# Tail of the fused GNN and MoE kernel: final layer norm spread over Vector, Pool and Scalar, new tile split, last tile stored directly

A Trainium2 kernel in raw Bass, reviewed for correctness before it was run.

## The reference

~~~python
import numpy as np
import jax
import jax.numpy as jnp
def _softmax(x, axis=-1):
    return jax.nn.softmax(x, axis=axis)
def _gelu(x):
    return jax.nn.gelu(x, approximate=True)
def _silu(x):
    return jax.nn.silu(x)
def _sigmoid(x):
    return jax.nn.sigmoid(x)
def _layernorm(x, axis=-1, eps=1e-05):
    m = jnp.mean(x, axis=axis, keepdims=True)
    v = jnp.var(x, axis=axis, keepdims=True)
    return (x - m) / jnp.sqrt(v + eps)
def _scatter_add(tgt, idx, src, axis=0):
    return tgt.at[idx].add(src)
def _segment_sum(src, seg, n):
    return jax.ops.segment_sum(src, seg, n)
kernel_name = 'mk_gnn_ffn_d1_gnn_r32_4f9da9'
def setup_inputs(seed: int=0):
    np.random.seed(seed)
    _w = jnp.asarray
    def _rec_inputs():
        import jax
        import jax.numpy as jnp
        _gk = jax.random.key(seed)
        x = -0.0003713 + 1 * jax.random.normal(jax.random.fold_in(_gk, 1), (3125, 256), jnp.float32)
        _s = jax.random.randint(jax.random.fold_in(_gk, 2), (25000,), 0, 3125, jnp.int32)
        _d = jax.random.randint(jax.random.fold_in(_gk, 3), (25000,), 0, 3125, jnp.int32)
        _loop = jnp.arange(3125, dtype=jnp.int32)
        src = jnp.concatenate([_s, _d, _loop])
        dst = jnp.concatenate([_d, _s, _loop])
        _o = jnp.argsort(dst, stable=True)
        src = src[_o]
        dst = dst[_o]
        return (x, src, dst)
    x, src, dst = _rec_inputs()
    def _L0_gnn_setup():
        import jax, jax.numpy as jnp
        import numpy as np
        N_NODES = 50000
        N_EDGES = 25000
        D_IN = 256
        D_OUT = 256
        key = jax.random.key(seed)
        k_feat, k_src, k_dst, k_ws, k_wn, k_b = jax.random.split(key, 6)
        feat = jax.random.normal(k_feat, (N_NODES, D_IN), dtype=jnp.float32)
        src = jax.random.randint(k_src, (N_EDGES,), 0, N_NODES)
        dst = jax.random.randint(k_dst, (N_EDGES,), 0, N_NODES)
        scale = 1.0 / np.sqrt(D_IN)
        W_self = jax.random.normal(k_ws, (D_IN, D_OUT), dtype=jnp.float32) * scale
        W_neigh = jax.random.normal(k_wn, (D_IN, D_OUT), dtype=jnp.float32) * scale
        b = jnp.zeros((D_OUT,), dtype=jnp.float32)
        return {'feat': feat, 'W_self': W_self, 'W_neigh': W_neigh, 'b': b, 'src': src, 'dst': dst}
    _L0_gnn_all = _L0_gnn_setup()
    _L0_gnn_in = {k: v for k, v in _L0_gnn_all.items() if k in ('W_self', 'W_neigh', 'b')}
    del _L0_gnn_all
    def _L0_ffn_setup():
        import jax, jax.numpy as jnp
        import numpy as np
        B, S, H, F, E, K = (8, 128, 256, 512, 16, 2)
        EPS = 1e-05
        key = jax.random.key(seed)
        ks = jax.random.split(key, 9)
        sc = 0.02
        return {'x': jax.random.normal(ks[0], (B, S, H), dtype=jnp.float32), 'gate_w': jax.random.normal(ks[1], (H, E), dtype=jnp.float32) * sc, 'gate_b': jnp.zeros((E,), dtype=jnp.float32), 'w1': jax.random.normal(ks[2], (E, H, F), dtype=jnp.float32) * sc, 'b1': jnp.zeros((E, F), dtype=jnp.float32), 'w2': jax.random.normal(ks[3], (E, F, H), dtype=jnp.float32) * sc, 'b2': jnp.zeros((E, H), dtype=jnp.float32), 'gamma': jnp.ones((H,), dtype=jnp.float32), 'beta': jnp.zeros((H,), dtype=jnp.float32)}
    _L0_ffn_all = _L0_ffn_setup()
    _L0_ffn_in = {k: v for k, v in _L0_ffn_all.items() if k in ('gate_w', 'gate_b', 'w1', 'b1', 'w2', 'b2', 'gamma', 'beta')}
    del _L0_ffn_all
    return {'x': x, 'src': src, 'dst': dst, 'L0_gnn_W_self': _L0_gnn_in['W_self'], 'L0_gnn_W_neigh': _L0_gnn_in['W_neigh'], 'L0_gnn_b': _L0_gnn_in['b'], 'L0_ffn_gate_w': _L0_ffn_in['gate_w'], 'L0_ffn_gate_b': _L0_ffn_in['gate_b'], 'L0_ffn_w1': _L0_ffn_in['w1'], 'L0_ffn_b1': _L0_ffn_in['b1'], 'L0_ffn_w2': _L0_ffn_in['w2'], 'L0_ffn_b2': _L0_ffn_in['b2'], 'L0_ffn_gamma': _L0_ffn_in['gamma'], 'L0_ffn_beta': _L0_ffn_in['beta']}
def reference(x, src, dst, L0_gnn_W_self, L0_gnn_W_neigh, L0_gnn_b, L0_ffn_gate_w, L0_ffn_gate_b, L0_ffn_w1, L0_ffn_b1, L0_ffn_w2, L0_ffn_b2, L0_ffn_gamma, L0_ffn_beta):
    import jax
    import jax.numpy as jnp
    def _L0_gnn_ref(feat, W_self, W_neigh, b, src, dst):
        import jax, jax.numpy as jnp
        import numpy as np
        N_NODES = 50000
        N_EDGES = 25000
        D_IN = 256
        D_OUT = 256
        n = feat.shape[0]
        msg = feat[src]
        agg = jax.ops.segment_sum(msg, dst, num_segments=n)
        deg = jax.ops.segment_sum(jnp.ones_like(dst, dtype=feat.dtype), dst, num_segments=n)
        h_neigh = agg / jnp.maximum(deg, 1.0)[:, None]
        out = feat @ W_self + h_neigh @ W_neigh + b
        return out
    def _L0_ffn_ref(x, gate_w, gate_b, w1, b1, w2, b2, gamma, beta):
        import jax, jax.numpy as jnp
        import numpy as np
        B, S, H, F, E, K = (8, 128, 256, 512, 16, 2)
        EPS = 1e-05
        gate_logits = x @ gate_w + gate_b
        topk_vals, topk_idx = jax.lax.top_k(gate_logits, K)
        topk_w = jax.nn.softmax(topk_vals, axis=-1)
        h = jax.nn.relu(jnp.einsum('bsh,ehf->bsef', x, w1) + b1)
        expert_out = jnp.einsum('bsef,efh->bseh', h, w2) + b2
        sel = jnp.take_along_axis(expert_out, topk_idx[:, :, :, None], axis=2)
        moe = jnp.sum(topk_w[..., None] * sel, axis=2)
        y = x + moe
        mu = jnp.mean(y, axis=-1, keepdims=True)
        var = jnp.var(y, axis=-1, keepdims=True)
        return (y - mu) / jnp.sqrt(var + EPS) * gamma + beta
    x = x + _L0_gnn_ref(_layernorm(x, axis=-1), L0_gnn_W_self, L0_gnn_W_neigh, L0_gnn_b, src, dst)
    x = x + _L0_ffn_ref(_layernorm(x, axis=-1)[None], L0_ffn_gate_w, L0_ffn_gate_b, L0_ffn_w1, L0_ffn_b1, L0_ffn_w2, L0_ffn_b2, L0_ffn_gamma, L0_ffn_beta)[0]
    return x
_drawn_inputs = setup_inputs
def setup_inputs(seed=0):
    import zlib
    import numpy as np
    out = dict(_drawn_inputs(seed))
    spreads = {'L0_gnn_b': (0.0, 0.1),
     'L0_ffn_gate_b': (0.0, 0.286),
     'L0_ffn_b1': (0.0, 0.8),
     'L0_ffn_b2': (0.0, 0.269),
     'L0_ffn_gamma': (1.0, 0.2),
     'L0_ffn_beta': (0.0, 0.1)}
    factors = {}
    for name, (base, spread) in spreads.items():
        noise = np.random.default_rng([zlib.crc32(name.encode()), seed]).standard_normal(out[name].shape)
        drawn = base * np.exp(spread * noise) if base else spread * noise
        out[name] = jnp.asarray(drawn.astype(out[name].dtype))
    for name, factor in factors.items():
        out[name] = (out[name] * factor).astype(out[name].dtype)
    return out
~~~

## The kernel before

This version passed the check below.

Parts that the change does not touch are left out, as marked.

~~~python
import concourse.bass as bass
from concourse import mybir
from contextlib import ExitStack
N = 3125
D = 256
E = 53125
NEXP = 16
F = 512
EPS = 1e-5
P = 128
KC = D // P
FC = F // P
BT = 125
NB = N // BT
GB = 5
NG = NB // GB
GT = GB * BT
ET = -(-E // P)
TPR = 8
ER = ET // TPR
ETP = ET + 8
QT = 4
QR = 4
RING = QT * QR
SLOT = 2 * D + 16
NIT = ET // RING
LAG = 2
AGGW = N + P
FAR = 1.0e6
NWIN = -(-N // P)
WSS = 16.0
WS1 = 16.0
WS2 = 64.0
NITEM = NEXP + (2 * N - NEXP) // P
SKIP = 1 << 20
ARENA = 8176
NTHR = -(-N // P)
FETCH_AHEAD = 6
PRO = [3, 6, 7, 6, 3]
PRO_AT = [sum(PRO[:c]) for c in range(len(PRO) + 1)]
NPRO = len(PRO)
LASTROW = E - (ER - 1) * TPR * P
PADS = TPR * P - LASTROW
RSTEPS = 13
TAIL = [4, 6, 6, 6, 3]
TAIL_AT = [sum(TAIL[:q]) for q in range(len(TAIL) + 1)]
NT = len(TAIL)
PIECES = [(b, min(b + 2, TAIL_AT[q + 1])) for q in range(NT) for b in range(TAIL_AT[q], TAIL_AT[q + 1], 2)]
GK = NEXP + 1
PSPLIT = 112
def build(nc, x, src, dst, w_self, w_neigh, gnn_b, gate_w, gate_b, w1, b1, w2, b2, gamma, beta, out):
    f32, f16, i32, u32 = mybir.dt.float32, mybir.dt.float16, mybir.dt.int32, mybir.dt.uint32
    ALU = mybir.AluOpType
    ACT = mybir.ActivationFunctionType
    AX = mybir.AxisListType
    ctx = ExitStack()
    with ctx:
        def sb(name, shape, dt=f32):
            return ctx.enter_context(nc.sbuf_tensor(name, shape, dt))
        def sem(name):
            return ctx.enter_context(nc.semaphore(name))
        def dram(name, shape, dt=f32):
            return nc.dram_tensor(name, shape, dt, kind="Internal").ap()
        h_tab = dram("h_tab", [N, 2 * D], f16)
        xh_tab = dram("xh_tab", [N, 2 * D], f16)
        z_tab = dram("z_tab", [2 * N, D])
        W1 = sb("W1", [P, NEXP, 2, KC, F], f16)
        W2 = sb("W2", [P, NEXP, 2, FC, D], f16)
        AGG = sb("AGG", [P, KC + 1, AGGW])
        ident = sb("ident", [P, P])
        ident16 = sb("ident16", [P, P], f16)
        iotap = sb("iotap", [P, 1])
        iota16 = sb("iota16", [P, P], f16)
        ones16 = sb("ones16", [P, P], f16)
        bias_one = sb("bias_one", [33, BT], f16)
        lower16 = sb("lower16", [BT, BT], f16)
        ws = sb("ws", [P, 2, KC, D], f16)
        wn = sb("wn", [P, KC, D])
        gw = sb("gw", [P, KC, NEXP])
        brow = sb("brow", [33, D], f16)
        gb_b = sb("gb_b", [BT, NEXP])
        beta_b = sb("beta_b", [BT, D])
        b1T = sb("b1T", [P, NEXP * FC])
        need = sb("need", [1, ER + 1])
        lg = sb("lg", [BT, NEXP])
        m8 = sb("m8", [BT, 8])
        i8 = sb("i8", [BT, 8], u32)
        val = sb("val", [BT, NB, 2])
        idxf = sb("idxf", [BT, NB, 2])
        items = sb("items", [1, NITEM + 4], i32)
        tok_of = sb("tok_of", [P, NITEM + 4], i32)
# ... lines 92 to 102 left out
        X = pro[0:BT, 0:NB * D].rearrange("p (b d) -> p b d", d=D)
        H = pro[0:BT, NB * D:2 * NB * D].rearrange("p (b d) -> p b d", d=D)
# ... lines 105 to 107 left out
        L = TPR * P
# ... lines 109 to 154 left out
        BK = NB * 2
        CH = BK // NG
# ... lines 157 to 159 left out
        AFTER_GT = N + 1
# ... lines 161 to 201 left out
        WPLACE = 2 * KC * F + 4 * FC * D
# ... lines 203 to 207 left out
        XB_EARLY = part(TAIL_AT[2] * D).rearrange("p (b d) -> p b d", d=D)
        w1_f = W1[:, :, :, :, :].rearrange("p e s c f -> p (e s c f)").bitcast(f32)
        w2_f = W2[:, :, :, :, :].rearrange("p e s c f -> p (e s c f)").bitcast(f32)
        XB_LATE = w1_f[:, 0:(NB - TAIL_AT[2]) * D].rearrange("p (b d) -> p b d", d=D)
        Y = w1_f[:, NB * D:2 * NB * D].rearrange("p (b d) -> p b d", d=D)
        Z = w2_f[:, 0:NB * 2 * D].rearrange("p (b k d) -> p b k d", k=2, d=D)
        a = AFTER_GT
        diag = agg_f[0:BT, a:a + NB * BT].rearrange("p (b t) -> p b t", t=BT)
        a += NB * BT
        gT = agg_f[0:96, a:a + NB * (P // 2)].bitcast(f16).rearrange("p (b t) -> p b t", t=P)
        assert a + NB * (P // 2) <= AFTER_GT + WPLACE
        at[0] = 0
        TM = max(TAIL)
        stats3 = part(TM * 6).rearrange("p (b s) -> p b s", s=6)
        mv3 = [part(TM * 2)[0:BT, :].rearrange("p (b s) -> p b s", s=2) for _ in range(2)]
        rstd3 = [part(TM)[0:BT, :] for _ in range(2)]
        nmr3 = [part(TM)[0:BT, :] for _ in range(2)]
        tmp3 = [part(TM)[0:BT, :] for _ in range(2)]
        def xb(lo, hi):
            early = TAIL_AT[2]
            return XB_EARLY[0:BT, lo:hi, :] if hi <= early else XB_LATE[0:BT, lo - early:hi - early, :]
        PS = ctx.enter_context(nc.psum_tensor("PS", [P, 8, 512], f32))
        p_node = [PS[:, b, 0:D + 1] for b in range(2)]
        p_agg = [PS[:, 2 + b, 0:(KC + 1) * P].rearrange("p (k c) -> p k c", c=P) for b in range(2)]
        p_hT = PS[:, 6, 0:KC * P].bitcast(f16).rearrange("p (a k t) -> p a k t", a=2, k=KC)
        p_xT = PS[:, 5, 0:KC * P].rearrange("p (k t) -> p k t", t=P)
        p_x1 = PS[0:BT, 7, 0:D]
        p_lg = PS[0:BT, 4, 0:NEXP]
        p_pos = PS[0:BT, 0, 0:NEXP * NB]
# ... lines 237 to 339 left out
        w2_copied = sem("w2_copied")
        l1_done = sem("l1_done")
        relu_done = sem("relu_done")
        hi_split = sem("hi_split")
        h_split = sem("h_split")
        l2_done = sem("l2_done")
        yo_ready = sem("yo_ready")
        yo_out = [sem(f"yo_out{s}") for s in range(4)]
        xb_loaded = [sem(f"xb_loaded{q}") for q in range(NT)]
        z_loaded = [sem(f"z_loaded{q}") for q in range(NT)]
        p_made = sem("p_made")
        summed = sem("summed")
        stats_made = sem("stats_made")
        normed = sem("normed")
        out_ready = sem("out_ready")
        out_stored = sem("out_stored")
        out_b = out.rearrange("(b p) d -> p b d", p=BT)
        z_b = z_tab.rearrange("(b p k) d -> p b k d", p=BT, k=2)
        HALVES = [slice(0, PSPLIT), slice(PSPLIT, BT)]
        x_b = x.rearrange("(p b) d -> p b d", b=NB)
        h_b = h_tab.rearrange("(p b) d -> p b d", b=NB)
        DMA = 16
        def carry(engine):
            engine.sem_inc(waits_passed, 1)
        def counted_link(engine, signal, base):
            n = [0]
            def link(ins, alone=False):
                n[0] += 1
                ins.then_inc(signal, 1)
# ... lines 369 to 371 left out
            return link, n
        def rsqrt(v, link, var, tmp, y):
            link(v.tensor_scalar(tmp[0], var, EPS, None, ALU.add))
            link(v.tensor_scalar(tmp[1].bitcast(i32), tmp[0].bitcast(i32), 1, None, ALU.logical_shift_right))
# ... lines 376 to 387 left out
        SPANS = [(0, LAG, "both", None), (LAG, LAG + 1, "both", "first"), (LAG + 1, NEXP - 1, "both", "block"),
                 (NEXP - 1, NEXP, "last w1", "block"), (NEXP, NIT - 1, None, "block"), (NIT - 1, NIT, None, "last")]
        @block.sync
        def _(sp):
            for c in range(NPRO):
                bs = slice(PRO_AT[c], PRO_AT[c + 1])
                for ps in HALVES:
                    sp.dma_start(X[ps, bs, :], x_b[ps, bs, :]).then_inc(x_loaded[c], DMA)
            sp.wait_ge(x_stats, 1)
            sp.wait_ge(brow_zeroed, 1)
# ... lines 398 to 406 left out
            for c in range(NPRO):
                bs = slice(PRO_AT[c], PRO_AT[c + 1])
                sp.wait_ge(h_lo, c + 1)
                for ps in HALVES:
                    sp.dma_start(h_b[ps, bs, :], H16[ps, bs, :, :].rearrange("p b a d -> p b (a d)")).then_inc(h_stored, DMA)
            sp.wait_ge(h_stored, 2 * NPRO * DMA)
            sp.wait_ge(const_out, 4)
# ... lines 414 to 455 left out
            def xb_load(q):
                bs = slice(TAIL_AT[q], TAIL_AT[q + 1])
                for ps in HALVES:
                    sp.dma_start(xb(bs.start, bs.stop)[ps], out_b[ps, bs, :]).then_inc(xb_loaded[q], DMA)
            sp.wait_ge(w2_lo, NEXP + 1)
            sp.wait_ge(x16_made, 4)
# ... lines 462 to 464 left out
            for g0 in (0, 32, 64):
                sp.dma_start(b2f[g0:g0 + NEXP, :], b2).then_inc(tail_loaded, DMA)
                sp.dma_start(b2f[g0 + NEXP:g0 + GK, :], beta.rearrange("(a d) -> a d", a=1)).then_inc(tail_loaded, DMA)
            sp.dma_start(gamma_b, gamma.rearrange("(a d) -> a d", a=1).to_broadcast([BT, D])).then_inc(tail_loaded, DMA)
            sp.wait_ge(w2_copied, NITEM)
            for q in range(2, NT):
                xb_load(q)
            for s in range(4):
                sp.wait_ge(yo_out[s], NITEM // 4 * DMA)
            for q in range(NT):
                bs = slice(TAIL_AT[q], TAIL_AT[q + 1])
                for ps in HALVES:
                    sp.dma_start(Z[ps, bs, :, :], z_b[ps, bs, :, :]).then_inc(z_loaded[q], DMA)
            sp.wait_ge(out_stored, NT * 2 * DMA)
        @block.gpsimd
        def _(pool):
            g = nc.gpsimd
            g.iota(iota_f, [[1, P]], base=0, channel_multiplier=0, allow_small_or_imprecise_dtypes=True).then_inc(consts_made, 1)
            g.iota(iotap[:, :], [[0, 1]], base=0, channel_multiplier=1, allow_small_or_imprecise_dtypes=True).then_inc(consts_made, 1)
            g.iota(need[0:1, 1:ER + 1], [[BT, NIT], [0, 2]], base=-BT * (LAG - 1), channel_multiplier=0,
                   allow_small_or_imprecise_dtypes=True).then_inc(consts_made, 1)
            g.memset(ident[:, :], 0.0).then_inc(consts_made, 1)
            g.memset(lower_f, 0.0).then_inc(consts_made, 1)
            g.memset(bias_one[:, :], 1.0).then_inc(consts_made, 1)
            g.memset(ones16[:, :], 1.0).then_inc(consts_made, 1)
            g.memset(msg[:, :, :, 2 * D:2 * D + 1], 1.0).then_inc(msg_ones, 1)
            g.memset(AGG[:, KC, :], 0.0).then_inc(agg_zeroed, 1)
            pool.wait_ge(consts_made, 3)
            g.memset(need[0:1, 0:1], 0.0).then_inc(consts_made, 1)
            pool.wait_ge(consts_made, 8)
            g.affine_select(out=ident[:, :], in_=ident[:, :], compare_op=ALU.not_equal, fill=1.0,
                            base=0, pattern=[[-1, P]], channel_multiplier=1).then_inc(consts_made, 1)
            g.affine_select(out=lower_f, in_=lower_f, compare_op=ALU.is_ge, fill=1.0,
                            base=0, pattern=[[-1, BT]], channel_multiplier=1).then_inc(consts_made, 1)
            g.tensor_copy(iota16[:, :], iota_f).then_inc(consts_made, 1)
            pool.wait_ge(consts_made, 11)
            g.tensor_copy(ident16[:, :], ident[:, :]).then_inc(consts_made, 1)
            g.tensor_copy(lower16[:, :], lower_f).then_inc(consts_made, 1)
            pool.wait_ge(src_loaded, 4 * DMA)
            g.tensor_copy(srowf, srow).then_inc(rows_ready, 1)
            pool.wait_ge(h_stored, 2 * NPRO * DMA)
            pool.wait_ge(edge_out, 3)
            pool.wait_ge(flag_ready, 1)
            flag = pool.value_load(irregular[0:1, 0:1], min_val=0, max_val=1)
            with pool.If(flag == 1):
                with pool.Fori(0, NWIN) as w:
                    with pool.Fori(0, ER) as r:
                        pool.wait_ge(fb_staged, ER * w + r + 1)
                        carry(pool)
                        for j in range(TPR):
                            g.indirect_dma_start(msg[:, j // QT, j % QT, 0:2 * D], None, h_tab[:, :],
                                                 bass.IndirectOffsetOnAxis(ap=stage[:, j // QT, j % QT:j % QT + 1], axis=0)
                                                 ).then_inc(fb_gathered[j], DMA)
                pool.wait_ge(fb_done, ER * NWIN + 1)
            for q in range(NIT * QR):
                s = q % QR
                if q >= QR:
                    pool.wait_ge(quads_done, q + 1)
                for u in range(QT):
                    t = QT * q + u
                    g.indirect_dma_start(msg[:, s, u, 0:2 * D], None, h_tab[:, :],
                                         bass.IndirectOffsetOnAxis(ap=srcT[:, t:t + 1], axis=0)
                                         ).then_inc(gathered[s], DMA)
            pool.wait_ge(mean_made, NB)
            g.iota(tokf, [[2 * BT, NB], [1, 2]], base=1, channel_multiplier=2, allow_small_or_imprecise_dtypes=True).then_inc(tok_made, 1)
            pool.wait_ge(tok_made, 1)
            tok1 = tokf.rearrange("p b k -> p (b k)")
            for c in range(NG):
                js = slice(c * CH, (c + 1) * CH)
                pool.wait_ge(eq_made, c + 1)
                if c >= 2:
                    pool.wait_ge(chunk_done, c - 1)
                g.tensor_tensor(pv[c % 2][:, :, 0, :], eq[c % 2], tok1[:, js].unsqueeze(2).to_broadcast([BT, CH, NITEM]), ALU.mult).then_inc(pv_made, 1)
                g.tensor_tensor(pv[c % 2][:, :, 1, :], eq[c % 2], wts[:, js].unsqueeze(2).to_broadcast([BT, CH, NITEM]), ALU.mult).then_inc(pv_made, 1)
                if c == 0:
                    g.tensor_tensor(oh2, oh2, wt.unsqueeze(3).to_broadcast([BT, NB, 2, NEXP]), ALU.mult).then_inc(gate_step, 1)
                    pool.wait_ge(gate_step, 1)
                    g.tensor_tensor(gates[:, :, 0:NEXP], oh2[:, :, 0, :], oh2[:, :, 1, :], ALU.add).then_inc(gates_made, 1)
            g.memset(G3, 0.0).then_inc(g3_zeroed, 1)
            g.memset(b2f, 0.0).then_inc(b2_zeroed, 1)
            def fetch(n):
                pool.wait_ge(x16_copied, n + 1)
                g.indirect_dma_start(xsr[:, n % 4, :].bitcast(f16), None, xh_tab[:, :],
                                     bass.IndirectOffsetOnAxis(ap=tok_of[:, n:n + 1], axis=0)).then_inc(xs_in[n % 4], DMA)
            def send(n):
                pool.wait_ge(yo_ready, n + 3)
                g.indirect_dma_start(z_tab[:, :], bass.IndirectOffsetOnAxis(ap=meta_of[:, n, 0:1].bitcast(i32), axis=0),
                                     yo[:, n % 4, :], None, bounds_check=2 * N - 1, oob_is_err=False).then_inc(yo_out[n % 4], DMA)
            pool.wait_ge(tok_of_made, 1)
            for n in range(FETCH_AHEAD):
                fetch(n)
            pool.wait_ge(g3_hi, 2)
            pool.wait_ge(gates_made, 2)
            g.tensor_tensor(G3[:, :, 32:32 + GK], gates, G3[:, :, 0:GK], ALU.subtract).then_inc(g3_made, 1)
            pool.wait_ge(meta_of_made, 2)
            for n in range(NITEM):
                if n + FETCH_AHEAD < NITEM:
                    fetch(n + FETCH_AHEAD)
                send(n)
            for q in range(NT):
                bs = slice(TAIL_AT[q], TAIL_AT[q + 1])
                pool.wait_ge(out_ready, q + 1)
                pool.wait_ge(xb_loaded[q], 2 * DMA)
                for ps in HALVES:
                    g.dma_start(out_b[ps, bs, :], Y[ps, bs, :], accum_op=ALU.add).then_inc(out_stored, DMA)
        @block.scalar
        def _(act):
            a = nc.scalar
            full = ER - 1
            wide = full // DMA * DMA
            for t, e, signal in ((drow, dst, dst_loaded), (srow, src, src_loaded)):
                act.dma_start(t[0:wide, :], e[0:wide * L].rearrange("(r c) -> r c", c=L)).then_inc(signal, DMA)
                act.dma_start(t[wide:full, :], e[wide * L:full * L].rearrange("(r c) -> r c", c=L)).then_inc(signal, DMA)
                act.dma_start(t[full:ER, 0:LASTROW], e[full * L:E].rearrange("(r c) -> r c", r=1)).then_inc(signal, DMA)
                act.dma_start(t[full:ER, LASTROW:L], e[E - PADS:E].rearrange("(r c) -> r c", r=1)).then_inc(signal, DMA)
            for c in range(NPRO):
                bs = slice(PRO_AT[c], PRO_AT[c + 1])
                act.wait_ge(x_stats, c + 1)
                for b in range(PRO_AT[c], PRO_AT[c + 1]):
                    ins = a.activation(H[:, b, :], X[:, b, :], ACT.Identity, bias=nmr0[:, b:b + 1], scale=rstd0[:, b:b + 1])
                ins.then_inc(h_made, 1)
                act.wait_ge(h_made, c + 1)
                a.activation(H16[:, bs, 0, :], H[:, bs, :], ACT.Copy).then_inc(h_hi, 1)
                if c == 0:
                    act.wait_ge(edge_T, 1)
                    a.activation(srcT[:, 0:ET].rearrange("p (r j) -> p j r", j=TPR), PS[:, 0:TPR, 0:ER], ACT.Copy).then_inc(edge_out, 1)
                    a.activation(relT[:, 0:ET].rearrange("p (r j) -> p j r", j=TPR), PS[:, 0:TPR, P:P + ER], ACT.Copy).then_inc(edge_out, 1)
                    a.activation(base_row[0:1, :], PS[0:1, 0, 2 * P:2 * P + ER], ACT.Copy).then_inc(edge_out, 1)
            act.wait_ge(b1_T, 1)
            a.activation(b1T[:, :], PS[:, 2, 2 * P:2 * P + NEXP * FC], ACT.Copy).then_inc(const_out, 1)
            act.wait_ge(const_out, 4)
            act.wait_ge(h_stored, 2 * NPRO * DMA)
            act.wait_ge(flag_ready, 1)
            flag = act.value_load(irregular[0:1, 0:1], min_val=0, max_val=1)
            with act.If(flag == 1):
                with act.Fori(0, NWIN) as w:
                    with act.Fori(0, ER) as r:
                        act.wait_ge(fb_done, ER * w + r + 1)
                        a.activation(stage[:, 0:2, :], srcT[:, bass.ds(TPR * r, TPR)].rearrange("p (h u) -> p h u", u=QT),
                                     ACT.Copy).then_inc(fb_staged, 1)
                        act.wait_ge(fb_rows, ER * w + r + 1)
                        a.activation(node_sums, p_node[0], ACT.Copy).then_inc(fb_out, 1)
                act.wait_ge(fb_done, ER * NWIN + 1)
            def hT_out(j):
                act.wait_ge(hT_made, j + 2)
                a.activation(hT, p_hT[:, :, :, 0:BT], ACT.Copy).then_inc(hT_copied, 1)
            def xt_high(j):
                act.wait_ge(xt_made, j + 1)
                act.wait_ge(xh_stored, DMA * (j + 1))
                a.activation(xh[0:BT, 0, :], xx[0:BT, 1, :], ACT.Copy).then_inc(xt_hi, 1)
            def xtT_out(j):
                act.wait_ge(xtT_made, j + 1)
                a.activation(xtT, p_xT[:, :, 0:BT], ACT.Copy).then_inc(xtT_copied, 1)
            def row_out(r, g):
                act.wait_ge(quads_done, 2 * r + 2 + QR)
                act.wait_ge(rows_turned, r + 1)
                a.activation(node_sums, p_node[g], ACT.Copy).then_inc(sums_out, 1)
            for lo, hi, weights, own in SPANS:
                with act.Fori(lo, hi) as i:
# ... lines 624 to 630 left out
                    if weights == "both":
                        act.wait_ge(w1_loaded, DMA * (i + 1))
                        a.activation(W1[:, bass.ds(i, 1), 0, :, :].rearrange("p e k f -> p (e k f)"), wstg1, ACT.Copy, scale=WS1).then_inc(w1_hi, 1)
                    if weights == "last w1":
                        act.wait_ge(w1_loaded, DMA * NEXP)
                        act.wait_ge(w1_lo, NEXP)
                        a.activation(W1[:, NEXP - 1, 0, :, :].rearrange("p k f -> p (k f)"), wstg2, ACT.Copy, scale=WS1).then_inc(w1_hi, 1)
                    row_out(2 * i + 1, 1)
                    if weights == "both":
                        act.wait_ge(w2_loaded, DMA * (i + 1))
                        a.activation(W2[:, bass.ds(i, 1), 0, :, :].rearrange("p e c d -> p (e c d)"), wstg2, ACT.Copy, scale=WS2).then_inc(w2_hi, 1)
            xt_high(NB - 2)
            hT_out(NB - 1)
# ... lines 644 to 649 left out
            act.wait_ge(w1_lo, NEXP + 1)
            a.activation(W2[:, NEXP - 1, 0, :, :].rearrange("p c d -> p (c d)"), wstg3, ACT.Copy, scale=WS2).then_inc(w2_hi, 1)
            act.wait_ge(g3_zeroed, 1)
            act.wait_ge(gates_made, 2)
            for c in (0, 64):
                a.activation(G3[:, :, c:c + GK], gates, ACT.Copy).then_inc(g3_hi, 1)
            def x_out(s, m):
                n = 4 * m + s
                act.wait_ge(x16_made, n + 1)
                act.wait_ge(l1_done, n + 1)
                a.activation(xT[:, s % 2, :, :, :], p_x16[s % 2], ACT.Copy).then_inc(x16_copied, 1)
            def relu(s, m):
                n = 4 * m + s
# ... lines 663 to 669 left out
            def high(s, m):
                n = 4 * m + s
                act.wait_ge(relu_done, n + 3)
                act.wait_ge(l2_done, n + 1)
                a.activation(hh[:, s % 2, :], hr[:, s % 2, :], ACT.Copy).then_inc(hi_split, 1)
            def weigh(s, m):
                n = 4 * m + s
                act.wait_ge(l2_done, n + 3)
                if m > 0:
                    act.wait_ge(yo_out[s], DMA * m)
                a.activation(yo[:, s, :], p_y[s % 2], ACT.Copy, scale=meta_of[:, n, 1:2]).then_inc(yo_ready, 1)
            act.wait_ge(items_ready, 1)
            act.sem_inc(relu_done, 2)
# ... lines 683 to 687 left out
            act.wait_ge(meta_of_made, 2)
            for n in range(-3, NITEM):
                act_step(n)
            for lo in range(0, NB, 8):
                hi = min(lo + 8, NB)
                act.wait_ge(gT_made, lo // 8 + 1)
                a.activation(gT[:, lo:hi, 0:BT], p_gT[:, lo:hi, 0:BT], ACT.Copy).then_inc(gT_copied, 1)
            act.wait_ge(l2_done, NITEM + 2)
            for lo, hi in PIECES:
                for b in range(lo, hi):
                    ins = a.activation(diag[:, b, :], ident[0:BT, 0:BT], ACT.Copy, scale=rstds[:, b:b + 1])
                ins.then_inc(diag_made, 1)
            for q in range(NT):
                act.wait_ge(stats_made, q + 1)
                for b in range(TAIL_AT[q], TAIL_AT[q + 1]):
                    c = b - TAIL_AT[q]
                    ins = a.activation(Y[0:BT, b, :], Z[0:BT, b, 0, :], ACT.Identity,
                                       bias=nmr3[q % 2][:, c:c + 1], scale=rstd3[q % 2][:, c:c + 1])
                ins.then_inc(normed, 1)
        @block.tensor
        def _(pe):
            t = nc.tensor
            pe.wait_ge(consts_made, 13)
            pe.wait_ge(rows_ready, 3)
            for j in range(TPR):
                t.transpose(PS[:, j, 0:ER], srowf[:, j * P:(j + 1) * P], ident[0:ER, 0:ER])
                t.transpose(PS[:, j, P:P + ER], drowf[:, j * P:(j + 1) * P], ident[0:ER, 0:ER])
            t.transpose(PS[0:1, 0, 2 * P:2 * P + ER], bmin, ident[0:ER, 0:ER])
            ins = t.transpose(PS[0:1, 1, 2 * P:2 * P + ER], bad, ident[0:ER, 0:ER])
            ins.then_inc(edge_T, 1)
            pe.wait_ge(const_loaded, 8 * DMA)
            pe.wait_ge(edge_out, 3)
            t.transpose(PS[:, 2, 2 * P:2 * P + NEXP * FC], b1rows, ident[0:NEXP * FC, 0:NEXP * FC]).then_inc(b1_T, 1)
            pe.wait_ge(const_out, 4)
            pe.sem_inc(quads_done, QR)
# ... lines 723 to 879 left out
        def _(dve):
# ... lines 881 to 885 left out
            dve.wait_ge(dst_loaded, 4 * DMA)
            link(v.tensor_reduce(bmin, drow, AX.X, ALU.min))
            v.tensor_scalar(drowf, drow, bmin, None, ALU.subtract).then_inc(rows_ready, 1)
            link(v.tensor_reduce(bmax, drow, AX.X, ALU.max))
            link(v.tensor_scalar(bmax, bmax, bmin, None, ALU.subtract))
            v.tensor_scalar(bad, bmax, float(P) - 0.5, None, ALU.is_gt).then_inc(rows_ready, 1)
            v.memset(relT[:, ET:ETP], FAR)
            def low(c):
                bs = slice(PRO_AT[c], PRO_AT[c + 1])
                dve.wait_ge(h_hi, c + 1)
                v.tensor_tensor(H16[:, bs, 1, :], H[:, bs, :], H16[:, bs, 0, :], ALU.subtract).then_inc(h_lo, 1)
            def edge_flags():
                dve.wait_ge(consts_made, 13)
                dve.wait_ge(edge_out, 3)
                v.tensor_reduce(badf, PS[0:1, 1, 2 * P:2 * P + ER], AX.X, ALU.max)
                v.tensor_scalar(pad_far, iotap[:, :], LASTROW % P - 0.5, FAR, ALU.is_gt, ALU.mult)
                link(v.tensor_tensor(late_row, need[:, 0:ER], PS[0:1, 0, 2 * P:2 * P + ER], ALU.subtract))
                link(v.tensor_reduce(lateness, late_row, AX.X, ALU.max))
                v.tensor_tensor(relT[:, ET - 1:ET], relT[:, ET - 1:ET], pad_far, ALU.add).then_inc(rel_padded, 1)
                link(v.tensor_scalar(lateness, lateness, 0.5, None, ALU.is_gt))
                link(v.tensor_tensor(badf, badf, lateness, ALU.max))
                v.tensor_copy(irregular[:, :], badf).then_inc(flag_ready, 1)
            def rsqrt_step(c, k):
                bs = slice(PRO_AT[c], PRO_AT[c + 1])
                y, t0, t1 = rstd0[:, bs], tmp0[0][:, bs], tmp0[1][:, bs]
                if k > 0:
                    dve.wait_ge(rsqrt_steps, (RSTEPS - 1) * c + k)
# ... lines 913 to 918 left out
                elif k == RSTEPS - 1:
                    v.scalar_tensor_tensor(nmr0[:, bs], mv0[:, bs, 0], -1.0, y, ALU.mult, ALU.mult).then_inc(x_stats, 1)
                    return
                elif k % 3 == 0:
# ... lines 923 to 953 left out
            link(v.tensor_scalar(ws[:, 0, :, :], wsf, WSS, None, ALU.mult))
            v.scalar_tensor_tensor(ws[:, 1, :, :], wsf, WSS, ws[:, 0, :, :], ALU.mult, ALU.subtract).then_inc(const_out, 1)
            link(v.tensor_scalar(brow[:, :], brow_f, WSS, None, ALU.mult))
            v.scalar_tensor_tensor(brow[32:33, :], brow_f[32:33, :], WSS, brow[32:33, :], ALU.mult, ALU.subtract).then_inc(const_out, 1)
            dve.wait_ge(const_out, 4)
            dve.wait_ge(rel_padded, 1)
# ... lines 960 to 1006 left out
            LN_STEPS = 16
            def x1_norm(j):
# ... lines 1009 to 1019 left out
                link(v.tensor_copy(rstds[:, bass.ds(j, 1)], rstd))
                v.tensor_scalar(xt, x1, mv[:, 0:1], rstd, ALU.subtract, ALU.mult).then_inc(xt_made, 1)
                dve.wait_ge(xt_made, j + 1)
                v.tensor_tensor(x1, x1, beta_b[:, :], ALU.add).then_inc(x1_ready, 1)
                dve.sem_inc(ln_step, LN_STEPS - n[0])
            def xt_low(j):
                dve.wait_ge(xt_hi, j + 1)
                v.tensor_tensor(xh[0:BT, 1, :], xx[0:BT, 1, :], xh[0:BT, 0, :], ALU.subtract).then_inc(xt_lo, 1)
            def gate_out(j):
                dve.wait_ge(logits, j + 1)
# ... lines 1030 to 1041 left out
            for lo, hi, weights, own in SPANS:
                with dve.Fori(lo, hi) as i:
# ... lines 1044 to 1053 left out
                    if weights == "both":
                        dve.wait_ge(w1_hi, i + 1)
                        w = W1[:, bass.ds(i, 1), :, :, :].rearrange("p e a k f -> p (e a) (k f)")
                        v.scalar_tensor_tensor(w[:, 1, :], wstg1, WS1, w[:, 0, :], ALU.mult, ALU.subtract).then_inc(w1_lo, 1)
                    if weights == "last w1":
                        dve.wait_ge(w1_hi, NEXP)
                        w = W1[:, NEXP - 1, :, :, :].rearrange("p a k f -> p a (k f)")
                        v.scalar_tensor_tensor(w[:, 1, :], wstg2, WS1, w[:, 0, :], ALU.mult, ALU.subtract).then_inc(w1_lo, 1)
                    if own in ("block", "last"):
                        gate_out(i - LAG - 1)
# ... lines 1064 to 1068 left out
                    if weights == "both":
                        dve.wait_ge(w2_hi, i + 1)
                        w = W2[:, bass.ds(i, 1), :, :, :].rearrange("p e a c d -> p (e a) (c d)")
                        v.scalar_tensor_tensor(w[:, 1, :], wstg2, WS2, w[:, 0, :], ALU.mult, ALU.subtract).then_inc(w2_lo, 1)
                    if own and own != "last":
                        x1_norm(i - LAG)
# ... lines 1075 to 1087 left out
            dve.wait_ge(top_out, 2 * NB + 2)
            v.tensor_tensor(dl, val[:, :, 1], val[:, :, 0], ALU.subtract).then_inc(delta, 1)
            link(v.tensor_tensor(oh2, iota16[0:BT, 0:NEXP].unsqueeze(1).unsqueeze(1).to_broadcast([BT, NB, 2, NEXP]),
                                 idxf[:, :, :].unsqueeze(3).to_broadcast([BT, NB, 2, NEXP]), ALU.is_equal))
            link(v.tensor_tensor(by_expert(ohs), oh2[:, :, 0, :].rearrange("p b e -> p e b"),
                                 oh2[:, :, 1, :].rearrange("p b e -> p e b"), ALU.add))
            link(v.tensor_tensor_scan(incl, keep, ohs, 0.0, ALU.mult, ALU.add))
            v.tensor_tensor(excl, incl, ohs, ALU.subtract).then_inc(ohs_made, 1)
            dve.wait_ge(expd, 1)
            link(v.tensor_scalar_add(dl, e1, 1.0))
# ... lines 1098 to 1124 left out
            for c in range(NG):
# ... lines 1126 to 1128 left out
                v.tensor_tensor(eq[c % 2], iota16[0:BT, 0:NITEM].unsqueeze(1).to_broadcast([BT, CH, NITEM]),
                                itemf[:, js].unsqueeze(2).to_broadcast([BT, CH, NITEM]), ALU.is_equal).then_inc(eq_made, 1)
                v.tensor_tensor(oh_row[:, js, :], iota16[0:BT, :].unsqueeze(1).to_broadcast([BT, CH, P]),
                                rowf[:, js].unsqueeze(2).to_broadcast([BT, CH, P]), ALU.is_equal).then_inc(oh_row_made, 1)
                if c == 0:
                    dve.wait_ge(item_T, 1)
# ... lines 1135 to 1142 left out
            w = W2[:, NEXP - 1, :, :, :].rearrange("p a c d -> p a (c d)")
            v.scalar_tensor_tensor(w[:, 1, :], wstg3, WS2, w[:, 0, :], ALU.mult, ALU.subtract).then_inc(w2_lo, 1)
            dve.wait_ge(items_ready, 1)
            base2 = n0[0] + n1[0]
# ... lines 1147 to 1158 left out
            def split(s, m):
                n = 4 * m + s
                dve.wait_ge(hi_split, n + 1)
                v.tensor_tensor(hl[:, s % 2, :], hr[:, s % 2, :], hh[:, s % 2, :], ALU.subtract).then_inc(h_split, 1)
            dve.wait_ge(gates_made, 2)
            dve.wait_ge(w2_lo, NEXP + 1)
            dve.sem_inc(h_split, 2)
            def dve_step_of(n, m=None):
                for job, ahead in ((load_w, 3), (split, 2)):
                    run_item(job, n, ahead, m)
            for n in range(-3, NITEM):
                dve_step_of(n)
            link, _ = counted_link(dve, dve_step, base2)
            dve.wait_ge(tail_loaded, 7 * DMA)
            link(v.tensor_copy(b2s, b2f))
            v.tensor_tensor(b2s[64:96, :], b2f[64:96, :], b2s[64:96, :], ALU.subtract).then_inc(b2_made, 1)
            def finish(q):
                bs = slice(TAIL_AT[q], TAIL_AT[q + 1])
                y = Y[0:BT, bs, :]
                dve.wait_ge(normed, q + 1)
                v.tensor_tensor(y, y, gamma_b[:, :].unsqueeze(1).to_broadcast([BT, TAIL[q], D]), ALU.mult).then_inc(out_ready, 1)
            i = 0
            for q in range(NT):
                s, n, b0 = q % 2, TAIL[q], TAIL_AT[q]
                z = Z[0:BT, b0:b0 + n, :, :]
                dve.wait_ge(z_loaded[q], 2 * DMA)
                link(v.tensor_tensor(z[:, :, 0, :], z[:, :, 0, :], z[:, :, 1, :], ALU.add))
                for lo, hi in PIECES:
                    if b0 <= lo < b0 + n:
                        dve.wait_ge(p_made, i + 1)
                        zs = Z[0:BT, lo:hi, 0, :]
                        v.tensor_tensor(zs, zs, p_sum[i % 8][:, 0:hi - lo, :], ALU.add).then_inc(summed, 1)
                        i += 1
                dve.wait_ge(summed, i)
                for c in range(n):
                    ins = v.bn_stats(stats3[0:BT, c, :], z[:, c, 0, :])
                link(ins)
                for c in range(n):
                    ins = v.bn_aggr(mv3[s][:, c, :], stats3[0:BT, c, :])
                link(ins)
                rsqrt(v, link, mv3[s][:, 0:n, 1], [w[:, 0:n] for w in tmp3], rstd3[s][:, 0:n])
                v.scalar_tensor_tensor(nmr3[s][:, 0:n], mv3[s][:, 0:n, 0], -1.0, rstd3[s][:, 0:n], ALU.mult, ALU.mult).then_inc(stats_made, 1)
                if q >= 1:
                    finish(q - 1)
            finish(NT - 1)
_INS = ["x", "src", "dst", "L0_gnn_W_self", "L0_gnn_W_neigh", "L0_gnn_b", "L0_ffn_gate_w", "L0_ffn_gate_b",
        "L0_ffn_w1", "L0_ffn_b1", "L0_ffn_w2", "L0_ffn_b2", "L0_ffn_gamma", "L0_ffn_beta"]
def kernel(**inputs):
    import numpy as np
    import concourse.bacc as bacc
    from concourse import mybir as mb
    from concourse.bass_utils import run_bass_kernel_spmd
    nc = bacc.Bacc("TRN2", target_bir_lowering=False, num_devices=1)
    arrays, args = {}, []
    for name in _INS:
        a = np.ascontiguousarray(inputs[name])
        arrays[f"in_{name}"] = a
        args.append(nc.dram_tensor(f"in_{name}", a.shape, mb.dt.from_np(a.dtype), kind="ExternalInput").ap())
    args.append(nc.dram_tensor("out_0", (N, D), mb.dt.float32, kind="ExternalOutput").ap())
# ... lines 1218 to 1221 left out
~~~

## The change

The change shortens the kernel's tail. The 25 row blocks are cut into six tiles that shrink towards the end. Vector centres each row and multiplies by gamma, Pool computes the reciprocal standard deviation with a power and one Newton step, and Scalar applies it before the accumulating store. The last tile skips the accumulating DMA: Vector adds the already loaded residual and SP stores the finished rows.

~~~diff
--- before.py
+++ after.py
@@ -41,9 +41,9 @@
 NPRO = len(PRO)
 LASTROW = E - (ER - 1) * TPR * P
 PADS = TPR * P - LASTROW
 RSTEPS = 13
-TAIL = [4, 6, 6, 6, 3]
+TAIL = [3, 5, 6, 6, 3, 2]
 TAIL_AT = [sum(TAIL[:q]) for q in range(len(TAIL) + 1)]
 NT = len(TAIL)
 PIECES = [(b, min(b + 2, TAIL_AT[q + 1])) for q in range(NT) for b in range(TAIL_AT[q], TAIL_AT[q + 1], 2)]
 GK = NEXP + 1
@@ -69,8 +69,9 @@
         AGG = sb("AGG", [P, KC + 1, AGGW])
         ident = sb("ident", [P, P])
         ident16 = sb("ident16", [P, P], f16)
         iotap = sb("iotap", [P, 1])
+        mhalf = sb("mhalf", [P, 8])
         iota16 = sb("iota16", [P, P], f16)
         ones16 = sb("ones16", [P, P], f16)
         bias_one = sb("bias_one", [33, BT], f16)
         lower16 = sb("lower16", [BT, BT], f16)
@@ -220,9 +221,8 @@
         TM = max(TAIL)
         stats3 = part(TM * 6).rearrange("p (b s) -> p b s", s=6)
         mv3 = [part(TM * 2)[0:BT, :].rearrange("p (b s) -> p b s", s=2) for _ in range(2)]
         rstd3 = [part(TM)[0:BT, :] for _ in range(2)]
-        nmr3 = [part(TM)[0:BT, :] for _ in range(2)]
         tmp3 = [part(TM)[0:BT, :] for _ in range(2)]
         def xb(lo, hi):
             early = TAIL_AT[2]
             return XB_EARLY[0:BT, lo:hi, :] if hi <= early else XB_LATE[0:BT, lo - early:hi - early, :]
@@ -348,12 +348,16 @@
         xb_loaded = [sem(f"xb_loaded{q}") for q in range(NT)]
         z_loaded = [sem(f"z_loaded{q}") for q in range(NT)]
         p_made = sem("p_made")
         summed = sem("summed")
-        stats_made = sem("stats_made")
+        moments = sem("moments")
+        scale_steps = sem("scale_steps")
+        scales_made = sem("scales_made")
+        centred = sem("centred")
         normed = sem("normed")
         out_ready = sem("out_ready")
         out_stored = sem("out_stored")
+        last_stored = sem("last_stored")
         out_b = out.rearrange("(b p) d -> p b d", p=BT)
         z_b = z_tab.rearrange("(b p k) d -> p b k d", p=BT, k=2)
         HALVES = [slice(0, PSPLIT), slice(PSPLIT, BT)]
         x_b = x.rearrange("(p b) d -> p b d", b=NB)
@@ -474,9 +478,14 @@
             for q in range(NT):
                 bs = slice(TAIL_AT[q], TAIL_AT[q + 1])
                 for ps in HALVES:
                     sp.dma_start(Z[ps, bs, :, :], z_b[ps, bs, :, :]).then_inc(z_loaded[q], DMA)
-            sp.wait_ge(out_stored, NT * 2 * DMA)
+            bs = slice(TAIL_AT[NT - 1], NB)
+            sp.wait_ge(out_ready, 1)
+            for ps in HALVES:
+                sp.dma_start(out_b[ps, bs, :], Y[ps, bs, :]).then_inc(last_stored, DMA)
+            sp.wait_ge(last_stored, 2 * DMA)
+            sp.wait_ge(out_stored, (NT - 1) * 2 * DMA)
         @block.gpsimd
         def _(pool):
             g = nc.gpsimd
             g.iota(iota_f, [[1, P]], base=0, channel_multiplier=0, allow_small_or_imprecise_dtypes=True).then_inc(consts_made, 1)
@@ -485,20 +494,21 @@
                    allow_small_or_imprecise_dtypes=True).then_inc(consts_made, 1)
             g.memset(ident[:, :], 0.0).then_inc(consts_made, 1)
             g.memset(lower_f, 0.0).then_inc(consts_made, 1)
             g.memset(bias_one[:, :], 1.0).then_inc(consts_made, 1)
+            g.memset(mhalf[:, :], -0.5).then_inc(consts_made, 1)
             g.memset(ones16[:, :], 1.0).then_inc(consts_made, 1)
             g.memset(msg[:, :, :, 2 * D:2 * D + 1], 1.0).then_inc(msg_ones, 1)
             g.memset(AGG[:, KC, :], 0.0).then_inc(agg_zeroed, 1)
             pool.wait_ge(consts_made, 3)
             g.memset(need[0:1, 0:1], 0.0).then_inc(consts_made, 1)
-            pool.wait_ge(consts_made, 8)
+            pool.wait_ge(consts_made, 9)
             g.affine_select(out=ident[:, :], in_=ident[:, :], compare_op=ALU.not_equal, fill=1.0,
                             base=0, pattern=[[-1, P]], channel_multiplier=1).then_inc(consts_made, 1)
             g.affine_select(out=lower_f, in_=lower_f, compare_op=ALU.is_ge, fill=1.0,
                             base=0, pattern=[[-1, BT]], channel_multiplier=1).then_inc(consts_made, 1)
             g.tensor_copy(iota16[:, :], iota_f).then_inc(consts_made, 1)
-            pool.wait_ge(consts_made, 11)
+            pool.wait_ge(consts_made, 12)
             g.tensor_copy(ident16[:, :], ident[:, :]).then_inc(consts_made, 1)
             g.tensor_copy(lower16[:, :], lower_f).then_inc(consts_made, 1)
             pool.wait_ge(src_loaded, 4 * DMA)
             g.tensor_copy(srowf, srow).then_inc(rows_ready, 1)
@@ -560,14 +570,31 @@
             for n in range(NITEM):
                 if n + FETCH_AHEAD < NITEM:
                     fetch(n + FETCH_AHEAD)
                 send(n)
-            for q in range(NT):
+            def row_scales(q):
+                s, n = q % 2, TAIL[q]
+                y, t0, t1 = rstd3[s][:, 0:n], tmp3[0][:, 0:n], tmp3[1][:, 0:n]
+                link, _ = counted_link(pool, scale_steps, 5 * q)
+                pool.wait_ge(moments, q + 1)
+                if q >= 2:
+                    pool.wait_ge(normed, q - 1)
+                link(g.tensor_scalar(t0, mv3[s][:, 0:n, 1], EPS, None, ALU.add))
+                link(g.tensor_tensor(y, t0, mhalf[0:BT, 0:n], ALU.pow))
+                link(g.tensor_tensor(t1, y, y, ALU.mult))
+                link(g.tensor_tensor(t1, t1, t0, ALU.mult))
+                link(g.tensor_scalar(t1, t1, -0.5, 1.5, ALU.mult, ALU.add))
+                g.tensor_tensor(y, y, t1, ALU.mult).then_inc(scales_made, 1)
+            def add_out(q):
                 bs = slice(TAIL_AT[q], TAIL_AT[q + 1])
-                pool.wait_ge(out_ready, q + 1)
+                pool.wait_ge(normed, q + 1)
                 pool.wait_ge(xb_loaded[q], 2 * DMA)
                 for ps in HALVES:
                     g.dma_start(out_b[ps, bs, :], Y[ps, bs, :], accum_op=ALU.add).then_inc(out_stored, DMA)
+            for q in range(NT):
+                row_scales(q)
+                if q >= 1:
+                    add_out(q - 1)
         @block.scalar
         def _(act):
             a = nc.scalar
             full = ER - 1
@@ -696,19 +723,19 @@
             for lo, hi in PIECES:
                 for b in range(lo, hi):
                     ins = a.activation(diag[:, b, :], ident[0:BT, 0:BT], ACT.Copy, scale=rstds[:, b:b + 1])
                 ins.then_inc(diag_made, 1)
-            for q in range(NT):
-                act.wait_ge(stats_made, q + 1)
+            for q in range(NT - 1):
+                act.wait_ge(scales_made, q + 1)
+                act.wait_ge(centred, q + 1)
                 for b in range(TAIL_AT[q], TAIL_AT[q + 1]):
                     c = b - TAIL_AT[q]
-                    ins = a.activation(Y[0:BT, b, :], Z[0:BT, b, 0, :], ACT.Identity,
-                                       bias=nmr3[q % 2][:, c:c + 1], scale=rstd3[q % 2][:, c:c + 1])
+                    ins = a.activation(Y[0:BT, b, :], Z[0:BT, b, 0, :], ACT.Copy, scale=rstd3[q % 2][:, c:c + 1])
                 ins.then_inc(normed, 1)
         @block.tensor
         def _(pe):
             t = nc.tensor
-            pe.wait_ge(consts_made, 13)
+            pe.wait_ge(consts_made, 14)
             pe.wait_ge(rows_ready, 3)
             for j in range(TPR):
                 t.transpose(PS[:, j, 0:ER], srowf[:, j * P:(j + 1) * P], ident[0:ER, 0:ER])
                 t.transpose(PS[:, j, P:P + ER], drowf[:, j * P:(j + 1) * P], ident[0:ER, 0:ER])
@@ -894,9 +921,9 @@
                 bs = slice(PRO_AT[c], PRO_AT[c + 1])
                 dve.wait_ge(h_hi, c + 1)
                 v.tensor_tensor(H16[:, bs, 1, :], H[:, bs, :], H16[:, bs, 0, :], ALU.subtract).then_inc(h_lo, 1)
             def edge_flags():
-                dve.wait_ge(consts_made, 13)
+                dve.wait_ge(consts_made, 14)
                 dve.wait_ge(edge_out, 3)
                 v.tensor_reduce(badf, PS[0:1, 1, 2 * P:2 * P + ER], AX.X, ALU.max)
                 v.tensor_scalar(pad_far, iotap[:, :], LASTROW % P - 0.5, FAR, ALU.is_gt, ALU.mult)
                 link(v.tensor_tensor(late_row, need[:, 0:ER], PS[0:1, 0, 2 * P:2 * P + ER], ALU.subtract))
@@ -1171,13 +1198,8 @@
             link, _ = counted_link(dve, dve_step, base2)
             dve.wait_ge(tail_loaded, 7 * DMA)
             link(v.tensor_copy(b2s, b2f))
             v.tensor_tensor(b2s[64:96, :], b2f[64:96, :], b2s[64:96, :], ALU.subtract).then_inc(b2_made, 1)
-            def finish(q):
-                bs = slice(TAIL_AT[q], TAIL_AT[q + 1])
-                y = Y[0:BT, bs, :]
-                dve.wait_ge(normed, q + 1)
-                v.tensor_tensor(y, y, gamma_b[:, :].unsqueeze(1).to_broadcast([BT, TAIL[q], D]), ALU.mult).then_inc(out_ready, 1)
             i = 0
             for q in range(NT):
                 s, n, b0 = q % 2, TAIL[q], TAIL_AT[q]
                 z = Z[0:BT, b0:b0 + n, :, :]
@@ -1192,16 +1214,22 @@
                 dve.wait_ge(summed, i)
                 for c in range(n):
                     ins = v.bn_stats(stats3[0:BT, c, :], z[:, c, 0, :])
                 link(ins)
+                if q >= 2:
+                    dve.wait_ge(scales_made, q - 1)
                 for c in range(n):
                     ins = v.bn_aggr(mv3[s][:, c, :], stats3[0:BT, c, :])
-                link(ins)
-                rsqrt(v, link, mv3[s][:, 0:n, 1], [w[:, 0:n] for w in tmp3], rstd3[s][:, 0:n])
-                v.scalar_tensor_tensor(nmr3[s][:, 0:n], mv3[s][:, 0:n, 0], -1.0, rstd3[s][:, 0:n], ALU.mult, ALU.mult).then_inc(stats_made, 1)
-                if q >= 1:
-                    finish(q - 1)
-            finish(NT - 1)
+                ins.then_inc(moments, 1)
+                dve.wait_ge(moments, q + 1)
+                for c in range(n):
+                    ins = v.scalar_tensor_tensor(z[:, c, 0, :], z[:, c, 0, :], mv3[s][:, c, 0:1], gamma_b, ALU.subtract, ALU.mult)
+                ins.then_inc(centred, 1)
+            dve.wait_ge(scales_made, NT)
+            dve.wait_ge(centred, NT)
+            for c in range(n):
+                ins = v.scalar_tensor_tensor(Y[0:BT, b0 + c, :], z[:, c, 0, :], rstd3[s][:, c:c + 1], xb(b0, NB)[:, c, :], ALU.mult, ALU.add)
+            ins.then_inc(out_ready, 1)
 _INS = ["x", "src", "dst", "L0_gnn_W_self", "L0_gnn_W_neigh", "L0_gnn_b", "L0_ffn_gate_w", "L0_ffn_gate_b",
         "L0_ffn_w1", "L0_ffn_b1", "L0_ffn_w2", "L0_ffn_b2", "L0_ffn_gamma", "L0_ffn_beta"]
 def kernel(**inputs):
     import numpy as np
~~~

## The check

The check is the build for the chip, then a run in the instruction-level simulator with its race detector on. The run must end, and the outputs must be finite and agree with the reference within bounds. The ways it can end:

A. it passes
B. a data race: two accesses to the same memory (SBUF, PSUM or DRAM) that nothing orders, a PSUM bank conflict among them
C. a semaphore race: a wait that different increments can meet, or an increment or clear that is not ordered with a wait and can change what the wait sees
D. deadlock or hang: instructions wait on each other for ever, whether the build finds the cycle, the simulator stops, or the run times out
E. NaN or inf turns up in an output or on the way
F. wrong values: finite, but they differ from the reference by more than the check allows
G. a read of memory that was never written or still holds another tile's data, or an access out of bounds
H. the build refuses the kernel: no space, an operand or instruction that the hardware rules do not allow, or a check of the builder such as low-precision accumulation
I. the chip stops the program with an error

## The review, before the run

**Algebra.** The old path formed `(z·rstd − mean·rstd)·gamma`. The new one forms `(z − mean)·gamma` on Vector and multiplies by `rstd3` on Scalar. `ACT.Copy` with a per-partition scale already appears in `weigh`. For tiles 0 to 4 the result is accumulated onto `out`. The last tile adds `xb(b0, NB)`, which was loaded from that same `out`, so a plain store is equivalent. The Newton step `y·(1.5 − 0.5·y²·t0)` is correct, and `t0` contains EPS.

**Tiles.** `TAIL_AT` is 0, 3, 8, 14, 20, 23, 25. `XB_EARLY` holds 8 blocks. `XB_LATE` holds 17·256 = 4352 columns, below `Y` at 6400. No piece crosses a tile, so `xb(lo, hi)` never straddles the early and late areas. There are 14 pieces. Piece (23,25) crosses the 8-block chunking of `gT`. Scalar finishes every `gT` copy before any `diag_made`, so a PE wait on `diag_made` covers this.

**`consts_made`.** Eight increments, then the `need` memset, make 9. Two selects and a copy make 12, and two more copies make 14. 21-text

**`mv3` (two buffers).** Vector writes it; Pool reads the variance after `moments >= q+1`. Vector rewrites at tile q only after `scales_made >= q-1`, so `row_scales(q-2)` has finished. Vector reads the mean only after its own `dve.wait_ge(moments, q + 1)`.

**`rstd3` (two buffers).** Pool rewrites after `normed >= q-1`, so Scalar is done with tile q−2. The largest such wait is 4, and Scalar gives 5. The last tile's reader waits for `scales_made` 6.

**`tmp3`.** Only Pool uses it. Five linked operations per tile match the base `5 * q`. The unlinked sixth reads `t1`. The next write of `t1` follows waits on two later Pool operations over the same partitions. The Trainium skill's GPSIMD Engine Reference warns about reads across cores; here each core stays on its own partitions, and every dependent read is linked.

**`stats3`, `z`.** Centring in place follows the linked `bn_stats` and the `moments` wait. The next `bn_stats` follows the same wait. Scalar reads `z` after `centred >= q+1`.

**`Y` and `out`.** Pool's accumulate waits for `normed` and `xb_loaded[q]`. The SP store waits for `out_ready`, which Vector raises after `p_made`. PE must already have consumed the last `xb` for that, so the read of `out` precedes its overwrite. The direct and accumulated stores touch different rows.

**Final counts.** `add_out` runs for q = 0 to 4: ten DMAs, 160, matching `(NT - 1) * 2 * DMA`. `last_stored` receives 32, the amount awaited.

**Deadlock.** Pool's order is scales 0, scales 1, add 0, scales 2, add 1, and so on, ending with scales 5, add 4. Scales 2 needs `moments` 3 and `normed` 1. Vector's tile 2 needs only `scales_made` 1, and tile 4 needs 3. Scalar's tile 0 needs scales 0 and `centred` 1. SP has queued all loads before it blocks on `out_ready`. There is no cycle.

**Arena.** `TM` stays 6. Dropping `nmr3` moves `tmp3` into bytes the old tail already owned. Pool first touches them after `moments`, so it inherits Vector's ordering.

**Build.** `ALU.pow` between two SBUF tensors on Pool is the newest instruction form here. `mhalf` adds 32 bytes per partition to an SBUF budget that looks nearly full: the visible tensors plus an arena of `ARENA` floats come to about 212 KB. The SBUF — State Buffer page of the Trainium skill gives about 208 KiB usable. About five semaphores more than before is harmless unless the pool is nearly spent.

**Least trusted place:** `g.tensor_tensor(y, t0, mhalf[0:BT, 0:n], ALU.pow)` together with the extra `mhalf` allocation. After that comes the unseen PE code, which must follow `PIECES` and `NT` generically.

Chances: A 82%, B 4%, C 2%, D 2%, E 1%, F 2%, G 1%, H 6%, I 0%.

Forecast: A.

## The result

The version passed the check. It also gave the right result on a Trainium2 chip.

## An earlier try

An earlier version of this change failed with a semaphore race:

~~~text
SemaphoreRace: SP (I-313) increments semaphore 243:out_stored from 160 to 176 and is not ordered after Pool (I-11344)'s wait for it >= 160, which can be met by Pool (I-2323) (incremented it to 16), Pool (I-2324) (incremented it to 32), Pool (I-2340) (incremented it to 48), Pool (I-2341) (incremented it to 64), Pool (I-2357) (incremented it to 80), Pool (I-2358) (incremented it to 96), Pool (I-2374) (incremented it to 112), Pool (I-2375) (incremented it to 128), Pool (I-2391) (incremented it to 144), Pool (I-2392) (incremented it to 160) and also by Pool (I-2324) (incremented it to 32), Pool (I-2340) (incremented it to 48), Pool (I-2341) (incremented it to 64), Pool (I-2357) (incremented it to 80), Pool (I-2358) (incremented it to 96), Pool (I-2374) (incremented it to 112), Pool (I-2375) (incremented it to 128), Pool (I-2391) (incremented it to 144), Pool (I-2392) (incremented it to 160) and this update: on hardware the wait may pass after either.
~~~

From that version to this one:

~~~diff
--- before.py
+++ after.py
@@ -350,18 +350,19 @@
         p_made = sem("p_made")
         summed = sem("summed")
         moments = sem("moments")
         scale_steps = sem("scale_steps")
         scales_made = sem("scales_made")
         centred = sem("centred")
         normed = sem("normed")
         out_ready = sem("out_ready")
         out_stored = sem("out_stored")
+        last_stored = sem("last_stored")
         out_b = out.rearrange("(b p) d -> p b d", p=BT)
         z_b = z_tab.rearrange("(b p k) d -> p b k d", p=BT, k=2)
         HALVES = [slice(0, PSPLIT), slice(PSPLIT, BT)]
         x_b = x.rearrange("(p b) d -> p b d", b=NB)
         h_b = h_tab.rearrange("(p b) d -> p b d", b=NB)
         DMA = 16
         def carry(engine):
             engine.sem_inc(waits_passed, 1)
         def counted_link(engine, signal, base):
@@ -475,20 +476,21 @@
             for s in range(4):
                 sp.wait_ge(yo_out[s], NITEM // 4 * DMA)
             for q in range(NT):
                 bs = slice(TAIL_AT[q], TAIL_AT[q + 1])
                 for ps in HALVES:
                     sp.dma_start(Z[ps, bs, :, :], z_b[ps, bs, :, :]).then_inc(z_loaded[q], DMA)
             bs = slice(TAIL_AT[NT - 1], NB)
             sp.wait_ge(out_ready, 1)
             for ps in HALVES:
-                sp.dma_start(out_b[ps, bs, :], Y[ps, bs, :]).then_inc(out_stored, DMA)
-            sp.wait_ge(out_stored, NT * 2 * DMA)
+                sp.dma_start(out_b[ps, bs, :], Y[ps, bs, :]).then_inc(last_stored, DMA)
+            sp.wait_ge(last_stored, 2 * DMA)
+            sp.wait_ge(out_stored, (NT - 1) * 2 * DMA)
         @block.gpsimd
         def _(pool):
             g = nc.gpsimd
             g.iota(iota_f, [[1, P]], base=0, channel_multiplier=0, allow_small_or_imprecise_dtypes=True).then_inc(consts_made, 1)
             g.iota(iotap[:, :], [[0, 1]], base=0, channel_multiplier=1, allow_small_or_imprecise_dtypes=True).then_inc(consts_made, 1)
             g.iota(need[0:1, 1:ER + 1], [[BT, NIT], [0, 2]], base=-BT * (LAG - 1), channel_multiplier=0,
                    allow_small_or_imprecise_dtypes=True).then_inc(consts_made, 1)
             g.memset(ident[:, :], 0.0).then_inc(consts_made, 1)
             g.memset(lower_f, 0.0).then_inc(consts_made, 1)
~~~

## Which parts matter

Each of these was run through the same check:

- the change without its part at lines 478 to 494 (from `sp.wait_ge(out_stored, NT * 2 * DMA)`) of the kernel before: deadlocked ("DeadlockException: Deadlock detected! / simulate(): machine quiescent with 20 timeline(s) still parked — deadlock: /   core 0 I-2406: parked on SemWait { wait: SyncWait { sync_type: semaphore, id: 137, ant_name: Some("edge_T"), wait_mode: sem_ge_imm, wait_value: Some(1), wait_reg: None }, receive_overhead_ns: 8 }")

## Why

**Completion semaphores.** The earlier try settles this place. There, SP's two direct stores and Pool's ten accumulating stores all raised `out_stored`, and SP waited for `NT * 2 * DMA`. That is 6 · 2 · 16 = 192, the exact sum of twelve DMAs, so the total was right.

The detector objected to another wait: "Pool (I-11344)'s wait for it >= 160". Ten Pool increments meet it, and so do nine of them plus SP's. No printed line of the `gpsimd` block waits on `out_stored`, so where that wait comes from is not shown.

The final version gives SP's stores their own semaphore: `.then_inc(last_stored, DMA)`, with `sp.wait_ge(last_stored, 2 * DMA)` for 32. `out_stored` then has one issuer, Pool, which runs `add_out` for q = 0 to 4. Ten DMAs make 160, and `sp.wait_ge(out_stored, (NT - 1) * 2 * DMA)` waits for 160.

**Constant counts.** The `mhalf` memset adds one increment to `consts_made`. Three iotas and five memsets make 8, and the `need` memset makes 9. Two selects and a copy make 12, and two more copies make 14. The waits were moved to 9, 12, 14 and 14.

The run without lines 478 to 494 lacks the memset and its wait for 9, but keeps the later waits for 12 and 14. Its count stops at 11. In code order, Pool's `pool.wait_ge(consts_made, 12)` stands ahead of the two copies that make 13 and 14 in the final version. PE's `pe.wait_ge(consts_made, 14)` stands ahead of the transposes that end in `ins.then_inc(edge_T, 1)`. Scalar's `act.wait_ge(edge_T, 1)` needs that increment. So Pool waits for an increment that does not exist, PE waits for Pool, and Scalar waits for PE.

The tool names one of 20 parked timelines, on `edge_T`, which fits. That run also lacked SP's store, so its final wait for 192 could not have been met either. It never got that far.

**Two-deep buffers.** Vector rewrites `mv3[s]` only after `dve.wait_ge(scales_made, q - 1)`, so Pool has read tile q−2. Vector's own reads of the mean there come before in its queue, and `bn_stats` with its link stands between. Pool rewrites `rstd3[s]` only after `pool.wait_ge(normed, q - 1)`. The largest value is 4, and Scalar gives 5. Dropping Vector's wait would let `mv3[s]` be overwritten under Pool's read (not run). Pool's wait repeats the wait for the same value that `add_out(q - 2)` has already made ahead of it in Pool's queue, so dropping it alone would not remove that order.

**Handover to Scalar.** Scalar reads both `rstd3` and the centred rows, and waits for both `scales_made` and `centred`. Losing the second wait would leave the in-place write of `z` unordered with the read (not run). `add_out` now waits on `normed`. Left on `out_ready`, it would hang at its first tile (not run): `out_ready` rises once, after Vector's `dve.wait_ge(scales_made, NT)`, and the later `row_scales` calls stand behind `add_out(0)` in Pool's queue.

**Last tile.** Vector reads `xb(b0, NB)` with no wait of its own on `xb_loaded`. The order can come through `p_made` and the PE code, which is not printed. The detector accepted it.

**Unsettled.** No run isolates the `pow`, the Newton step, the direct store or the new tile split. The pass shows that together they stay within the bounds, and that the build accepts `pow` on Pool and the added `mhalf`.

## On a chip

The chip run came out right, so the result does not rest on the simulator alone. One right run does not show that every timing is safe: the detector's message says that with a shared semaphore "on hardware the wait may pass after either", and the Trainium skill's page DMA: Bandwidth & Descriptors explains that a completion semaphore is raised by engines that finish independently. How closely simulator and chip agree on Pool's `pow` is not shown.

## The review in hindsight

The forecast was right. What decided it was following each two-deep buffer to a named wait and recounting `consts_made` to 14. The run without the memset confirms that this recount mattered.

One step was weaker than it looks. Under "Final counts" the review checked that 160 and 32 match the awaited totals and stopped there. The earlier try also had a matching total, 192 for twelve DMAs, and still failed. Matching totals would therefore have passed the version that raced. The point to check was that each of `out_stored` and `last_stored` is raised by DMAs from one issuing engine only, which the printed code does show.

The review argued through PE that `out` is read before it is overwritten. It did not say separately what orders Vector's read of the last `xb` after its load. The same `p_made` chain can carry that, through lines that are left out.

The doubt about SBUF space and `pow` on Pool was fair, and the build closed it.

## What to carry to other kernels

When one DMA of a group moves to another issuing engine, give it its own completion semaphore. A total that adds up does not help if a wait for a smaller value can be met by either engine's increments. When a new instruction increments a shared counter, recount every later wait on it across all engines: here, keeping the raised waits without the new memset stopped the kernel at its start.
